# A change to a kernel

A Trainium2 kernel in raw Bass. Each change is traced through the code before it is run; then its result is given, and at the end why.

## The inputs

From the reference program:

~~~python
kernel_name = 'mk_gps_d1_gnn_r8_c30f04'
~~~

The reference program's inputs, by name, type and shape:

~~~text
x: float32 [1250, 512]
src: int32 [20000]
dst: int32 [20000]
L0_gnn_eps: float32 []
L0_gnn_W1: float32 [512, 1024]
L0_gnn_b1: float32 [1024]
L0_gnn_g1: float32 [1024]
L0_gnn_be1: float32 [1024]
L0_gnn_W2: float32 [1024, 512]
L0_gnn_b2: float32 [512]
L0_gnn_g2: float32 [512]
L0_gnn_be2: float32 [512]
L0_mix_Wq: float32 [512, 512]
L0_mix_bq: float32 [512]
L0_mix_Wk: float32 [512, 512]
L0_mix_bk: float32 [512]
L0_mix_Wv: float32 [512, 512]
L0_mix_bv: float32 [512]
L0_mix_Wp: float32 [512, 512]
L0_mix_bp: float32 [512]
L0_ffn_hash_proj: float32 [4, 512, 64]
L0_ffn_W1: float32 [64, 512, 256]
L0_ffn_W2: float32 [64, 256, 512]
~~~

## The kernel

This version passes the check below. Parts that the changes do not touch are left out, as marked.

~~~python
import concourse.bass as bass
from concourse import mybir
from contextlib import ExitStack
F32 = mybir.dt.float32
I32 = mybir.dt.int32
U32 = mybir.dt.uint32
BF16 = mybir.dt.bfloat16
F16 = mybir.dt.float16
F32R = mybir.dt.float32r
ALU = mybir.AluOpType
ACT = mybir.ActivationFunctionType
AX = mybir.AxisListType
N = 1250
NT = 10
D = 512
# ... lines 16 to 24 left out
NX, NY = 9, 6
# ... lines 26 to 28 left out
def rows(i):
    return min(128, N - 128 * i)
# ... lines 31 to 44 left out
def front_schedule():
# ... lines 46 to 63 left out
    for i in range(NT):
        k = begin + pair * i
        xt = k - (3.0 if i else 1.5)
# ... lines 67 to 121 left out
    for t in range(8):
        at(last + 4.4 + 2.6 * t, "w1h", t)
        at(last + 5.4 + 2.6 * t, "w1l", t)
# ... lines 125 to 146 stand in the diff
        for b in banks:
            filled[b] += 1
        plan[key] = [(b, filled[b]) for b in banks]
    mix, nb = 0, 0
    for step in order:
        kind = step[0]
        if kind == "xt":
# ... lines 154 to 172 left out
        elif kind in ("flag", "z"):
# ... lines 174 to 176 left out
        elif kind in ("m", "p"):
# ... lines 178 to 196 left out
    for step in expert_order():
# ... lines 198 to 200 left out
def expert_order():
    order = [("tr", 0)]
    for r in range(32):
        order += [("tr", r + 1)] if r + 1 < 32 else []
        order.append(("up", r))
        order += [("down", r - 1)] if r >= 2 else []
        order.append(("hid", r))
        order += [("down", 0)] if r == 0 else []
    return order + [("down", 31)]
def gnn_mix_moe(nc, x_in, edg_in, chk_in, low_in, w1g, w2g, wqkvp, hp_in, vec_in, brow_in, cst_in, we_in, out):
# ... lines 211 to 217 stand in the diff
        def sem(name):
            return ctx.enter_context(nc.semaphore("s_" + name))
        mm, transpose = nc.tensor.matmul, nc.tensor.transpose
        V, A, G = nc.vector, nc.scalar, nc.gpsimd
# ... lines 222 to 228 left out
        def big(first, size):
            return BIG1[:, first:first + size] if first < SPLIT else BIG2[:, first - SPLIT:first - SPLIT + size]
# ... lines 231 to 233 left out
        def by(ap, k):
            return ap.rearrange("p (k n) -> p k n", k=k)
        XA = sb("XA", [128, NT, D])
        CST = sb("CST", [128, 743])
        VEC = sb("VEC", [128, 45])
        XG4 = sb("XG4", [128, D])
        KSUM = sb("KSUM", [128, D])
        KVB = sb("KVB", [128, 4, 128])
        KSB = sb("KSB", [128, 4, 128])
# ... lines 243 to 250 left out
        ST = sb("ST", [128, NT, 6])
        MV = sb("MV", [128, NT, 2])
        RR = sb("RR", [128, NT])
        NM = sb("NM", [128, NT])
# ... lines 255 to 265 left out
        PS = ctx.enter_context(nc.psum_tensor("PS", [128, 8, 512], F32))
# ... lines 267 to 276 left out
        XT0, XN0, AT0, QT0, KK0, TM0, RW0, BR0, OH0 = 0, 10000, 20240, 27896, 32896, 34944, 36992, 41088, 42112
# ... lines 278 to 302 left out
        ZR = [XG4[:, 0:418], KVB[:, :, :].rearrange("p r e -> p (r e)")[:, 0:418], XG4[:, 0:418]]
        ML, MH = by(rounded(AT0, 2048), 4), by(rounded(AT0 + 2048, 2048), 4)
        MHf = MH.bitcast(F32)
        W1, W1L, W1H = by(big(XN0, 4096), 8), by(rounded(XN0, 4096), 8), by(rounded(XN0 + 4096, 4096), 8)
        W1Hf = W1H.bitcast(F32)
        W2, W2L, W2H = by(big(KK0, 4096), 8), by(rounded(KK0, 4096), 8), by(rounded(RW0, 4096), 8)
        W2Hf = W2H.bitcast(F32)
        H1AT = [QT0 + N * t for t in range(4)] + [AT0 + N * t for t in range(4)]
        H1, H1L = [big(a, N) for a in H1AT], [rounded(a, N) for a in H1AT]
        H1HAT = [AT0 + 4 * N, AT0 + 5 * N, BR0, BR0 + N, SPLIT - N, XN0, XN0 + 4096, XN0 + N]
# ... lines 313 to 319 stand in the diff
        OHW = big(TM0 + 512, 256)
# ... lines 321 to 334 stand in the diff
            return S1[:, off[0] - n:off[0]]
        IOTAQ = scr(64).bitcast(F16)
        BEFORE = scr(16).rearrange("p (a b) -> p a b", a=4)
        SAME = scr(20)
        MX, IR, RANK = scr(40), scr(40), scr(40)
        PICK = scr(80).rearrange("p (i k h) -> p i k h", i=NT, k=2)
        REST = scr(20)
        SEL = scr(10).bitcast(BF16)
# ... lines 343 to 348 stand in the diff
        OHE = RT[:, 0:640].bitcast(BF16).rearrange("p (i k e) -> p i k e", i=NT, k=2)
        PRD = RT[:, 640:1920].rearrange("p (i k e) -> p i k e", i=NT, k=2)
# ... lines 351 to 354 left out
        RT5 = [RT[:, q:q + D] for q in range(0, 4608, D)]
        XG = [TM2[:, 0, :], TM2[:, 1, :], TM2[:, 2, :], XG4[:, :], *RT5[0:NX - 4]]
        HG = S1[:, 900:1412].rearrange("p (s d) -> p s d", s=2)
# ... lines 358 to 366 stand in the diff
        HALVED = [NPR, 31]
        def slot(e):
            return e if e < NR else slot(2 * ((e - NR) // 2) + (e - NR) % 2)
        order = front_schedule()
        plan = bank_plan(order)
        ro = expert_order()
        def at_of(key):
            return plan[key][0]
        full = [sem(f"full{b}") for b in range(8)]
        moved = [sem(f"moved{b}") for b in range(8)]
        sd_row = [sem(f"d_row{i}") for i in range(NT)]
# ... lines 378 to 386 stand in the diff
         s_phi, s_ksum, s_g, s_ope, s_qr, s_qe, s_q, s_atr, s_agg, s_hth, s_htl, s_qz, s_qzl,
         s_kvt, s_mh) = (
# ... lines 389 to 400 stand in the diff
        EX = big(20240, 2048)
        L2 = big(22288, 20 * M2).rearrange("p (a q) -> p a q", a=20)
        R2F = big(24336, 20 * NEXP).rearrange("p (a e) -> p a e", a=20)
        V2 = big(26384, NEXP)[0:M2, :]
        V3 = big(26448, NEXP)[0:M2, :]
        T2 = big(26512, NEXP)[0:M2, :].bitcast(I32)
        S2 = big(26576, NEXP)[0:M2, :].bitcast(I32)
        IT, IS = big(26640, 1)[0:M2, :].bitcast(I32), big(26641, 1)[0:M2, :].bitcast(I32)
# ... lines 409 to 412 left out
        def stored(sems, last, n):
            return [(sems[q % n], 16 * (q // n + 1)) for q in range(max(0, last - n + 1), last + 1)]
# ... lines 415 to 419 left out
        def end_of_experts(eng):
# ... lines 421 to 423 left out
            for sm, value in stored(sd_ys, 31, NY):
                eng.wait_ge(sm, value)
        def tensor(pe):
# ... lines 427 to 435 left out
            for step in order:
# ... lines 437 to 470 left out
                elif kind == "ks":
                    b, use = bank(step)
                    pe.wait_ge(s_ksum, NT)
                    mm(PS[:, b, :], KVB[:, 0, :], KSUM[:, :], start=True, stop=True).then_inc(full[b], 1)
# ... lines 475 to 535 left out
                elif kind == "zb":
# ... lines 537 to 543 left out
                    for r in range(4):
                        b, use = plan[step][r]
                        g = slice(32 * r, 32 * r + 32)
                        mm(PS[:, b, 0:w], SELB[g, :], ZR[c][g, 0:w], start=True, stop=True).then_inc(full[b], 1)
# ... lines 548 to 563 left out
                elif kind == "m":
# ... lines 565 to 568 left out
                    mm(PS[:, b, :], KVB[:, r, :], WP[:, r, :], start=True, stop=True).then_inc(full[b], 1)
# ... lines 570 to 580 left out
            for t in range(8):
                for c, (o, w) in enumerate(CH):
                    b, use = bank(("h1", t, c))
                    if c == 0:
                        pe.wait_ge(s_w1s, t + 1)
# ... lines 586 to 600 left out
            for t in range(4):
                f = slice(128 * t, 128 * t + 128)
                for ks in (range(4), range(4, 8)):
                    for c, (o, w) in enumerate(CH):
# ... lines 605 to 607 left out
                        for k in ks:
                            if t == 0 and c == 0:
                                pe.wait_ge(s_w2s, k + 1)
                                pe.wait_ge(s_h1s, k + 1)
                            ins = products(PS[:, b, 0:w], W2H[:, k, f], W2L[:, k, f], H1H[k][:, o:o + w], H1L[k][:, o:o + w],
                                           k == 0, k == 7)
                        if ks[0] == 4:
                            ins.then_inc(full[b], 1)
                if t:
# ... lines 617 to 623 stand in the diff
                    ins.then_inc(full[b], 1)
            rows_of_x(3)
            for step in route_order():
                kind = step[0]
                if kind in ("lgp", "lgt"):
                    i, n, g = step[1], rows(step[1]), step[1] // 4
                    if kind == "lgp":
                        b, use = bank(("lg", i))
                        bh, uh = at_of("hpm")
                        pe.wait_ge(moved[bh], uh)
                    b, use = at_of(("lg", i))
# ... lines 635 to 641 stand in the diff
                    i, n, (b, use) = step[1], rows(step[1]), bank(step)
                    bx, ux = at_of(("xat", 3, i // 4))
                    pe.wait_ge(moved[bx], ux)
                    for k in range(4):
                        ins = transpose(PS[0:n, b, 128 * k:128 * k + 128], H2[:, k, 128 * i:128 * i + n], IDN)
                    ins.then_inc(full[b], 1)
            pe.wait_ge(s_pool, 3)
            pe.wait_ge(s_ohs, 2)
            b, use = bank("below0")
            mm(PS[:, b, 0:512], TRIB[:, :], OHS[:, 0:8, :], start=True, stop=False)
# ... lines 652 to 658 left out
            mm(PS[:, b, 64:128], ONEB[:, :], OHS[:, 0, :], start=False, stop=True).then_inc(full[b], 1)
            b, use = bank("slots")
            pe.wait_ge(s_par, 6)
            for j in range(20):
                if j % 10 == 0:
                    pe.wait_ge(s_lq, j // 10 + 1)
# ... lines 665 to 671 left out
            for step in ro:
# ... lines 673 to 675 left out
                if kind == "tr":
                    pe.wait_ge(sd_xg[r % NX], 16 * (r // NX + 1))
                    for k in range(4):
                        ins = transpose(PS[:, b, 128 * k:128 * k + 128], XG[r % NX][:, 128 * k:128 * k + 128], IDN)
                elif kind == "up":
                    bt, ut = at_of(("tr", r))
                    pe.wait_ge(moved[bt], ut)
                    if r in HALVED:
                        pe.wait_ge(sd_half, 32 * (HALVED.index(r) + 1))
# ... lines 685 to 711 left out
        def vector(dve):
            done = [0]
            def link(ins):
                done[0] += 1
                ins.then_inc(s_link, 1)
                dve.wait_ge(s_link, done[0])
# ... lines 718 to 720 left out
            dve.wait_ge(s_pool, 1)
            for step in order:
                kind = step[0]
                if kind == "prep" and step[1] == 0:
# ... lines 725 to 731 left out
                    V.scalar_tensor_tensor(KEYF, KBI, float(WIN), REL, ALU.mult, ALU.add).then_inc(s_key, 1)
# ... lines 733 to 797 left out
                elif kind == "ata":
# ... lines 799 to 802 left out
                    if g:
                        bp, up = at_of(("at", g - 1))
# ... lines 805 to 902 left out
            def norm(t, s, m, key, buf, gam, bet):
# ... lines 904 to 915 left out
                V.tensor_tensor(m[:, 7:8], bet, m[:, 6:7], ALU.subtract).then_inc(s_nb, 1)
            for t in range(8):
                if t >= 2:
                    dve.wait_ge(s_relu, t - 1)
# ... lines 920 to 925 left out
                V.tensor_tensor(W2L[:, t, :], W2[:, t, :], W2Hf[:, t, :], ALU.subtract).then_inc(s_w2s, 1)
                for q in ([t - 1] if t else []) + ([7] if t == 7 else []):
                    for c, (o, w) in enumerate(CH):
                        dve.wait_ge(s_h1h, 3 * q + c + 1)
                        ins = V.tensor_tensor(H1L[q][:, o:o + w], H1[q][:, o:o + w], H1Hf[q][:, o:o + w], ALU.subtract)
                    ins.then_inc(s_h1s, 1)
            def add_x(f):
                for g, (a, e) in enumerate(GROUPS):
# ... lines 934 to 936 left out
                    dve.wait_ge(s_relu, 9 + f if f < 3 else 12 + g)
                    V.tensor_tensor(H2[:, f, o:o + w], H2[:, f, o:o + w], PS[:, b, 0:w], ALU.add).then_inc(moved[b], 1)
            V.tensor_copy(TRIB[:, :], TRI).then_inc(s_ohs, 1)
# ... lines 940 to 947 left out
            for t in range(4):
                if t >= 2:
                    dve.wait_ge(s_relu, 8 + t - 1)
# ... lines 951 to 953 left out
                if t == 1:
                    b, use = at_of("hpm")
                    dve.wait_ge(full[b], use)
                    V.tensor_tensor(HP, HP, PS[:, b, 0:256].unsqueeze(1).broadcast_to([128, 4, 256]),
                                    ALU.subtract).then_inc(moved[b], 1)
            V.memset(LG[96:128, 36:40, :], 0.0).then_inc(s_lgz, 1)
            add_x(3)
            def pick():
# ... lines 962 to 974 left out
                V.scalar_tensor_tensor(SEL.rearrange("p (i k) -> p i k", i=NT), REST.rearrange("p (i k) -> p i k", i=NT), -1.0,
                                       VAL.unsqueeze(2).broadcast_to([128, NT, 2]), ALU.mult, ALU.add).then_inc(s_sel, 1)
                dve.wait_ge(s_sel, 1)
# ... lines 978 to 982 left out
                V.tensor_tensor(OHS, OHE[:, :, 0, :], OHE[:, :, 1, :], ALU.add).then_inc(s_ohs, 1)
                link(V.tensor_copy(SELI, SEL))
                V.tensor_scalar(ODDI, SELI, 1, None, ALU.bitwise_and).then_inc(s_sel, 1)
                dve.wait_ge(s_sel, 2)
                V.tensor_scalar(SELI, SELI, 1, None, ALU.arith_shift_right).then_inc(s_sel, 1)
                pairs = SEL.rearrange("p (i k) -> p i k", i=NT)
                V.tensor_tensor(SAME.rearrange("p (i k) -> p i k", i=NT)[:, :, 1:2], pairs[:, :, 0:1], pairs[:, :, 1:2],
                                ALU.is_equal).then_inc(s_sel, 1)
                dve.wait_ge(s_sel, 3)
                link(V.tensor_copy(PAIR, SELI))
                V.tensor_tensor(RP, IOTA[:, 0:32].unsqueeze(1).broadcast_to([128, 20, 32]),
                                PAIR.unsqueeze(2).broadcast_to([128, 20, 32]), ALU.is_equal).then_inc(s_sel, 1)
            for step in route_order():
                kind = step[0]
                if kind == "am":
# ... lines 998 to 1002 left out
                    link(V.tensor_reduce(MX[:, m].unsqueeze(2), LG[:, m, :], AX.X, ALU.max))
                    eq = EQB[:, 0:4 * (e - a), :]
# ... lines 1005 to 1024 stand in the diff
                b, use = at_of(f"below{q}")
                before = PS[:, b, 0:64 * (e - i)].rearrange("p (i e) -> p i e", e=NEXP).unsqueeze(2).broadcast_to(
                    [128, e - i, 2, NEXP])
                dve.wait_ge(full[b], use)
                V.tensor_tensor(PRD[:, i:e, :, :], OHE[:, i:e, :, :], before, ALU.mult).then_inc(moved[b], 1)
                dve.wait_ge(moved[b], use)
            link(V.tensor_reduce(RAW.unsqueeze(2), PRD.rearrange("p i k e -> p (i k) e"), AX.X, ALU.add))
            dve.wait_ge(s_par, 4)
            link(V.tensor_tensor(QS, RAW, SIGN, ALU.mult))
            link(V.tensor_tensor(QP, QS, BASE, ALU.add))
            for h in range(2):
                hs = slice(10 * h, 10 * h + 10)
                V.tensor_tensor(LQ[:, hs, :], IOTAQ.unsqueeze(1).broadcast_to([128, 10, 128]),
                                QP[:, hs].unsqueeze(2).broadcast_to([128, 10, 128]), ALU.is_equal).then_inc(s_lq, 1)
# ... lines 1039 to 1042 left out
            link(V.tensor_scalar(VIDX[:, 1, :], PS[:, b, 0:32], 0.5, 8192.0, ALU.is_lt, ALU.mult))
            V.scalar_tensor_tensor(SCIDX[:, :], PS[:, b, 0:32], -1.0, VIDX[:, 1, :], ALU.add, ALU.add).then_inc(moved[b], 1)
            dve.wait_ge(moved[b], use)
            V.tensor_scalar(TIDX[:, :], SCIDX[:, :], 1, None, ALU.arith_shift_right).then_inc(s_tidx, 1)
            b, use = at_of("most")
            dve.wait_ge(full[b], use)
# ... lines 1049 to 1054 stand in the diff
                    dve.wait_ge(full[b], use)
                    if r >= 2:
# ... lines 1057 to 1062 stand in the diff
                        dve.wait_ge(sd_ys[r % NY], 16 * (r // NY))
                    V.tensor_copy(YS[r % NY], PS[:, b, :]).then_inc(moved[b], 1)
            end_of_experts(dve)
# ... lines 1066 to 1076 stand in the diff
            act.dma_start(CST[:, :], cst_in[:, 0:743]).then_inc(sd_cst, 16)
            act.dma_start(WK, wqkvp[0].rearrange("(k p) n -> p k n", p=128)).then_inc(sd_w["k"], 16)
            act.dma_start(VEC[:, :], vec_in[:, :]).then_inc(sd_vec, 16)
# ... lines 1080 to 1084 left out
            for step in order:
                kind = step[0]
                if kind == "sq":
                    q = slice(*BATCH[step[1]])
                    act.wait_ge(s_st, BATCH[step[1]][1])
                    if step[1] == 0:
                        act.wait_ge(s_pool, 2)
                    A.activation(RR[:, q], MV[:, q, 1], ACT.Sqrt, bias=EPS[:, 0:1]).then_inc(s_sq, 1)
                elif kind == "xn":
                    i, n = step[1], rows(step[1])
                    act.wait_ge(s_rr, 1 + sum(i >= b for _, b in BATCH[:-1]))
                    A.activation(XN[0:n, i, :], XA[0:n, i, :], ACT.Identity, bias=NM[0:n, i:i + 1],
                                 scale=RR[0:n, i:i + 1]).then_inc(s_xn, 1)
                elif kind == "xtc":
# ... lines 1099 to 1101 left out
                    A.copy(XT[:, :, 128 * i:128 * i + n], pv).then_inc(moved[b], 1)
                elif kind == "xh":
                    i, n = step[1], rows(step[1])
                    act.wait_ge(s_xn, i + 1)
                    A.copy(XNH[0:n, i, :], XN[0:n, i, :]).then_inc(s_xh, 1)
                elif kind == "oh" and SRC_ON_ACT[step[1]]:
# ... lines 1108 to 1122 left out
                    A.activation(SRCOH[:, g % OHG, 0:m, :], DIF[:, d0:d0 + m, :], ACT.Relu, bias=ONE,
                                 scale=-1.0).then_inc(s_soa, 1)
                elif kind == "kexp":
# ... lines 1126 to 1130 left out
                    A.activation(w, u, ACT.Relu, bias=ONE[0:n, :], scale=-1.0).then_inc(s_kr, 1)
                    act.wait_ge(s_kr, i + 1)
                    A.activation(w, w, ACT.Exp, scale=-1.0).then_inc(s_ke, 1)
                elif kind == "gts":
                    for k in range(4):
# ... lines 1136 to 1139 left out
                        A.copy(GTS[:, k, :], PS[:, b, :]).then_inc(moved[b], 1)
                elif kind == "qact":
# ... lines 1142 to 1151 left out
                    A.activation(e1, PS[:, b, 0:w], ACT.Relu, bias=NBQ[:, r:r + 1], scale=-1.0).then_inc(s_qr, 1)
                    A.activation(QT[:, r, o:o + w], PS[:, b, 0:w], ACT.Identity, bias=BQ1[:, r:r + 1]).then_inc(moved[b], 1)
                    act.wait_ge(s_qr, m + 1)
                    A.activation(e1, e1, ACT.Exp, scale=-1.0).then_inc(s_qe, 1)
                elif kind == "conv":
# ... lines 1157 to 1163 left out
                    A.copy(ATR[j % 3][:, 0:w], AT16[:, i, o:o + w]).then_inc(s_atr, 1)
                elif kind == "qzh":
# ... lines 1166 to 1168 left out
                    A.copy(QZH[:, r, o:o + w], QT[:, r, o:o + w]).then_inc(s_qz, 1)
                elif kind == "hth":
# ... lines 1171 to 1173 left out
                    A.copy(HTH[:, f, o:o + w], XT[:, f, o:o + w]).then_inc(s_hth, 1)
                elif kind == "mh":
                    r, (b, use) = step[1], at_of(("m", step[1]))
                    act.wait_ge(full[b], use)
                    A.copy(MH[:, r, :], PS[:, b, :]).then_inc(s_mh, 1)
                elif kind == "w1h":
# ... lines 1180 to 1182 left out
                    A.copy(W1H[:, t, :], W1[:, t, :]).then_inc(s_w1h, 1)
            def norm(t, m, buf):
                act.wait_ge(s_nv, t + 1)
                A.activation(m[:, 3:4], m[:, 2:3], ACT.Sqrt).then_inc(s_ns, 1)
                act.wait_ge(s_nb, t + 1)
                for a, e in GROUPS if t == 11 else [(0, NT)]:
                    part = buf[:, 128 * a:min(128 * e, N)]
                    A.activation(part, part, ACT.Relu, bias=m[:, 7:8], scale=m[:, 5:6]).then_inc(s_relu, 1)
            for t in range(8):
                for c, (o, w) in enumerate(CH):
                    b, use = at_of(("h1", t, c))
                    act.wait_ge(full[b], use)
                    A.activation(H1[t][:, o:o + w], PS[:, b, 0:w], ACT.Identity, bias=b1[:, t:t + 1]).then_inc(moved[b], 1)
                norm(t, BMV[:, t % 2, :], H1[t])
                for q in ([t - 1] if t else []) + ([7] if t == 7 else []):
                    act.wait_ge(s_relu, q + 1)
# ... lines 1199 to 1201 left out
                    for c, (o, w) in enumerate(CH):
                        A.copy(H1H[q][:, o:o + w], H1[q][:, o:o + w]).then_inc(s_h1h, 1)
            for t in range(4):
                for c, (o, w) in enumerate(CH):
                    b, use = at_of(("h2", t, c))
                    act.wait_ge(full[b], use)
                    A.activation(H2[:, t, o:o + w], PS[:, b, 0:w], ACT.Identity, bias=b2[:, t:t + 1]).then_inc(moved[b], 1)
                norm(8 + t, BMV[:, t % 2, :], H2[:, t, :])
            for step in route_order():
                kind = step[0]
                if kind == "lgc":
                    i, n, (b, use) = step[1], rows(step[1]), at_of(("lg", step[1]))
# ... lines 1214 to 1239 stand in the diff
                if kind == "tr":
                    act.wait_ge(full[b], use)
                    if r >= 2:
                        bu, uu = at_of(("up", r - 2))
                        act.wait_ge(full[bu], uu)
                    A.copy(XTT[s][:, :], PS[:, b, :]).then_inc(moved[b], 1)
                elif kind == "up":
                    act.wait_ge(full[b], use)
# ... lines 1248 to 1254 stand in the diff
                full_act(act)
            for i in range(NT):
# ... lines 1257 to 1264 stand in the diff
            G.memset(MV[:, :, :], 1.0).then_inc(s_pool, 1)
            G.memset(big(AT0, 6390), 0.0)
            G.memset(EPS[:, :], 1e-5).then_inc(s_pool, 1)
            G.memset(ONEB[:, :], 1.0).then_inc(s_pool, 1)
            G.memset(KVB[:, 0, :], 1.0).then_inc(s_pool, 1)
            for step in order:
                kind = step[0]
                if kind == "phi":
                    i, n = step[1], rows(step[1])
                    u = PHI[i % 4][0:n, :]
                    pool.wait_ge(s_phi, i + 1)
                    if i == 0:
                        G.tensor_copy(KSUM[:, :], u).then_inc(s_ksum, 1)
                    else:
                        pool.wait_ge(s_ksum, i)
                        G.tensor_tensor(KSUM[0:n, :], KSUM[0:n, :], u, ALU.add).then_inc(s_ksum, 1)
                elif kind == "wide":
                    pool.wait_ge(s_key, NKEY["flag"])
                    far = pool.value_load(FLAGI[0:1, 0:1], min_val=0, max_val=2000)
                    with pool.If(far >= WIN):
                        wide_pool(pool)
# ... lines 1286 to 1292 stand in the diff
                                     bounds_check=N - 1, oob_is_err=False).then_inc(sd_xg[r % NX], 16)
            def scatter_pair(r):
                b, use = at_of(("down", r))
                pool.wait_ge(moved[b], use)
                G.indirect_dma_start(out=y_d[:, :], out_offset=bass.IndirectOffsetOnAxis(ap=SCIDX[:, r:r + 1], axis=0),
# ... lines 1298 to 1300 left out
            def chain(ins):
                step[0] += 1
                ins.then_inc(s_par, 1)
                pool.wait_ge(s_par, step[0])
            pool.wait_ge(s_sel, 4)
            chain(G.tensor_copy(ODD, ODDI))
            chain(G.tensor_scalar(SIGN, ODD, -2.0, 1.0, ALU.mult, ALU.add))
            chain(G.tensor_tensor(BASE, SAME, SIGN, ALU.mult))
            chain(G.tensor_tensor(BASE, BASE, ODD, ALU.subtract))
            pool.wait_ge(s_sel, 5)
# ... lines 1311 to 1318 stand in the diff
                gather_pair(r)
            b, use = at_of("slots")
            pool.wait_ge(moved[b], use)
            pool.wait_ge(sd_yz, 16 * 20)
            for r in range(32):
# ... lines 1324 to 1329 stand in the diff
            scatter_pair(31)
            end_of_experts(pool)
            most = pool.value_load(FLAGI[0:1, 1:2], min_val=0, max_val=2 * N)
            with pool.If(most >= 64):
                full_pool(pool)
        def sync(sp):
            def load_expert(e):
                sp.dma_start(ring[slot(e)], we_in[e]).then_inc(sd_we[e // 2 % NPR], 16)
            def load_half(e, h):
                sp.dma_start(ring[slot(e)][:, 1024 * h:1024 * h + 1024],
                             we_in[e][:, 1024 * h:1024 * h + 1024]).then_inc(sd_we[e // 2 % NPR] if h else sd_half, 16)
            sp.dma_start(EDG[:, :, :], edg_in.rearrange("p (a t) -> p a t", a=2)).then_inc(sd_edg, 16)
            sp.dma_start(CHK[:, 0:2, :], chk_in.rearrange("p (a t) -> p a t", a=2)).then_inc(sd_edg, 16)
            for i in range(NT):
                n = rows(i)
                sp.dma_start(XA[0:n, i, :], x_in[128 * i:128 * i + n, :]).then_inc(sd_row[i], 16)
                if i == 2:
                    sp.dma_start(LOROW[:, :], low_in[:, 0:NG]).then_inc(sd_edg, 16)
                    sp.dma_start(FRWi, low_in[:, NG:NG + ET]).then_inc(sd_edg, 16)
            sp.wait_ge(s_q, 12)
            sp.dma_start(WV, wqkvp[1].rearrange("(k p) n -> p k n", p=128)).then_inc(sd_w["v"], 16)
            sp.wait_ge(s_key, NKEY["flag"])
            for b, use in plan["agg", 2]:
                sp.wait_ge(full[b], use)
# ... lines 1354 to 1356 left out
            sp.dma_start(big(XN0, 4096), w1g[:, :]).then_inc(sd_w1, 16)
            b, use = at_of(("kvt",))
            sp.wait_ge(full[b], use)
            sp.dma_start(W2, w2g.rearrange("(k p) n -> p k n", p=128)).then_inc(sd_w2, 16)
            sp.wait_ge(s_pool, 5)
            for i in range(20):
                n = min(128, 2 * N - 128 * i)
                sp.dma_start(y_d[128 * i:128 * i + n, :], ZERO[0:n, :]).then_inc(sd_yz, 16)
            b, use = at_of(("h1", 7, 2))
            sp.wait_ge(full[b], use)
            sp.dma_start(HP, hp_in.rearrange("(k p) n -> p k n", p=128)).then_inc(sd_hp, 16)
            load_expert(0)
            load_expert(1)
            b, use = at_of(("h2", 3, 2))
# ... lines 1371 to 1382 stand in the diff
                if r == NPR:
                    b, use = at_of(("up", 0))
                    sp.wait_ge(full[b], use)
                    load_half(2 * r, 0)
                    load_half(2 * r + 1, 0)
                b, use = at_of(("down", r - NPR))
                sp.wait_ge(full[b], use)
# ... lines 1390 to 1395 left out
                    load_expert(2 * r + 1)
            b, use = at_of(("down", 26))
# ... lines 1398 to 1404 stand in the diff
                full_sp(sp)
            for i in range(NT):
                n = rows(i)
                sp.dma_start(YL[0:n, i, :, :], yv[128 * i:128 * i + n, :, :]).then_inc(sd_row[i], 16)
        def wide_dve(eng):
            n = [0]
            def link(ins):
                n[0] += 1
                ins.then_inc(ra["dve"], 1)
                eng.wait_ge(ra["dve"], n[0])
            for i in range(NT):
                m = rows(i)
                V.tensor_tensor(XNF[0:m, i, :], XNLf[0:m, i, :], XNHf[0:m, i, :], ALU.add).then_inc(ra["x"], 1)
            for i in range(NT):
# ... lines 1419 to 1421 left out
                V.tensor_scalar(XT[:, :, 128 * i:128 * i + m], pv, OPE[:, 0:1], None, ALU.mult).then_inc(ra["u"], 1)
            eng.wait_ge(ra["u"], NT)
            with eng.Fori(0, ET) as i:
                n[0] = 0
                link(V.tensor_copy(DC[:, 0:1], DSTC[:, bass.ds(i, 1)]))
                V.tensor_copy(IC[:, 0:1], SRCC[:, bass.ds(i, 1)]).then_inc(ra["idx"], 1)
                for q in range(5):
# ... lines 1429 to 1431 left out
                    if q == 4:
                        eng.sem_clear(ra["sum"])
                    win = XT[:, :, 250 * q:250 * q + 250].rearrange("p (b f) w -> p b f w", b=2)
                    add = PS[:, 4:6, 0:500].rearrange("p b (f w) -> p b f w", f=2)
                    link(V.tensor_tensor(win, add, win, ALU.add))
                eng.sem_clear(ra["dve"])
            n[0] = 0
            link(V.tensor_copy(HTH, XT))
            V.tensor_tensor(HTL, XT, HTHf, ALU.subtract).then_inc(ra["end"], 1)
            eng.sem_clear(ra["dve"])
        def wide_sp(eng):
# ... lines 1443 to 1447 left out
            eng.wait_ge(ra["end"], 1)
        def wide_pool(eng):
            eng.wait_ge(ra["s"], 16 * NT)
            with eng.Fori(0, ET):
                eng.wait_ge(ra["idx"], 1)
                eng.sem_clear(ra["idx"])
                G.indirect_dma_start(out=GXW, out_offset=None, in_=xn_d[:, :],
                                     in_offset=bass.IndirectOffsetOnAxis(ap=IC[:, 0:1], axis=0)).then_inc(fu["xg"], 16)
                eng.drain().then_inc(ra["row"], 1)
        def wide_pe(eng):
# ... lines 1458 to 1466 left out
            with eng.Fori(0, ET):
                eng.wait_ge(ra["row"], 1)
                eng.sem_clear(ra["row"])
                for q in range(5):
                    eng.wait_ge(ra["one"], q + 1)
                    if q == 4:
                        eng.sem_clear(ra["one"])
# ... lines 1474 to 1477 left out
            eng.wait_ge(ra["end"], 1)
        def take(eng, name, value):
            eng.wait_ge(fu[name], value)
            eng.sem_clear(fu[name])
        def full_dve(eng):
            n = [0]
            def link(ins):
                n[0] += 1
                ins.then_inc(fu["dve"], 1)
                eng.wait_ge(fu["dve"], n[0])
# ... lines 1488 to 1493 left out
            V.memset(DC[:, 0:1], 0.0).then_inc(fu["tab"], 1)
# ... lines 1495 to 1498 left out
            link(V.tensor_scalar(T2, T2, 1, None, ALU.arith_shift_right))
            link(V.tensor_scalar(V3, V2, 0.5, 8192.0, ALU.is_lt, ALU.mult))
            link(V.scalar_tensor_tensor(V3, V2, -1.0, V3, ALU.add, ALU.add))
            link(V.tensor_copy(S2, V3))
            eng.sem_clear(fu["dve"])
            with eng.Fori(0, NEXP) as e:
                n[0] = 0
                link(V.tensor_copy(IT, T2[:, bass.ds(e, 1)]))
                link(V.tensor_copy(IS, S2[:, bass.ds(e, 1)]))
# ... lines 1508 to 1513 stand in the diff
                take(eng, "down", 1)
                V.tensor_copy(YS[0][0:M2, :], PS[0:M2, 4, :]).then_inc(fu["yc"], 1)
                take(eng, "sc", 1)
            V.memset(DC[:, 1:2], 0.0).then_inc(fu["end"], 1)
        def full_pool(eng):
            with eng.Fori(0, NEXP):
                take(eng, "idx", 1)
                G.indirect_dma_start(out=XG[0][0:M2, :], out_offset=None, in_=xx_d[:, :],
                                     in_offset=bass.IndirectOffsetOnAxis(ap=IT, axis=0)).then_inc(fu["xg"], 16)
                eng.drain().then_inc(fu["row"], 1)
                take(eng, "yc", 1)
                G.indirect_dma_start(out=y_d[:, :], out_offset=bass.IndirectOffsetOnAxis(ap=IS, axis=0),
                                     in_=YS[0][0:M2, :], in_offset=None, bounds_check=2 * N - 1,
                                     oob_is_err=False).then_inc(fu["ys"], 16)
                eng.drain().then_inc(fu["sc"], 1)
        def full_sp(eng):
            with eng.Fori(0, NEXP) as e:
                take(eng, "load", 1)
                eng.dma_start(EX[:, :], we_in[bass.ds(e, 1), :, :].rearrange("a p n -> (a p) n")).then_inc(fu["w"], 16)
            take(eng, "end", 1)
        def full_act(eng):
            with eng.Fori(0, NEXP):
                take(eng, "gelu", 1)
                A.activation(HT[:, 0, 0:2 * M2], PS[:, 2, 0:2 * M2], ACT.Gelu).then_inc(fu["hid"], 1)
        def full_pe(eng):
            take(eng, "tab", 1)
            for j in range(20):
# ... lines 1541 to 1547 stand in the diff
                last.then_inc(fu["xt"], 1)
                take(eng, "xc", 1)
                take(eng, "w", 16)
                for f2 in range(2):
                    for k in range(4):
                        last = mm(PS[:, 2, M2 * f2:M2 * f2 + M2], EX[:, 256 * k + 128 * f2:256 * k + 128 * f2 + 128],
                                  XTT[0][:, 128 * k:128 * k + M2], start=(k == 0), stop=(k == 3))
                last.then_inc(fu["gelu"], 1)
                take(eng, "hid", 1)
# ... lines 1557 to 1559 left out
                last.then_inc(fu["down"], 1)
# ... lines 1561 to 1583 left out
def kernel(**inputs):
# ... lines 1585 to 1620 left out
    ins, args = {}, []
    for name, a in arrays.items():
        a = np.ascontiguousarray(a)
        ins[f"in_{name}"] = a
        args.append(nc.dram_tensor(f"in_{name}", a.shape, _mybir.dt.from_np(a.dtype), kind="ExternalInput").ap())
# ... lines 1626 to 1629 left out
~~~

## The check

Each version is built for the chip and then run in the instruction-level simulator with its race detector on. The run must end, and the outputs must be finite and agree with the reference within bounds. A version can fail by a data race, a semaphore race, a deadlock, NaN or inf, wrong values, a read of memory that it has not written, or a refusal by the build. The simulator fills memory that was never written with NaN and refuses most reads of bytes that still belong to an earlier tile. The race detector takes semaphore waits and drains, with what follows from them, as order. Queue order serves between TensorE's matmuls and transposes, except in the row-tile case below; on another engine it does not order a compute instruction's write after an earlier compute instruction's read, whatever the distance. It also counts as data races, when nothing orders them, two engines on one PSUM bank and 32-partition quadrant, reads included; two matmuls from different row tiles of one tiling mode into one bank and quadrant; and two Pool instructions in which different Q7 cores both read or both write the same 16 partitions, the cores being counted from each operand's start partition. A wait on an engine's compute instruction covers its earlier compute instructions. Most reads of SBUF or PSUM bytes last written under another tensor's name are refused, padding included.

## Change 1, to the kernel above

~~~diff
--- before.py
+++ after.py
@@ -125,22 +125,16 @@
     return [step for _, _, step in sorted(due)]
 GROUPS = [(0, 4), (4, 8), (8, NT)]
 ARGMAX = [(0, 6), (6, NT)]
-STATS = [(0, 6), (6, NT)]
 def route_order():
     order = [("lgp", i) for i in range(5)]
-    for i in range(6):
-        order += [("rt", i), ("lgt", i)] if i < 5 else [("lgp", i), ("lgt", i), ("rt", i)]
-        order += [("lgc", i), ("xac", i), ("sta", i)]
-    order += [("rv", 0), ("am", 0)]
-    for i in (6, 7):
+    for i in range(NT):
+        order += [("lgp", i)] if i >= 5 else []
+        order += [("lgt", i), ("lgc", i)]
+        order += [("am", 0)] if i == 5 else []
+    order.append(("am", 1))
+    for i in range(NT):
         order += [("rt", i), ("xac", i)]
-    for i in range(6, NT):
-        order += [("lgp", i), ("lgt", i), ("lgc", i)]
-    order += [("rs", 0), ("sta", 6), ("sta", 7), ("am", 1)] + [("nrm", i) for i in range(4)]
-    for i in (8, 9):
-        order += [("rt", i), ("xac", i)]
-    order += [("pick",), ("nrm", 4), ("nrm", 5), ("sta", 8), ("sta", 9), ("rv", 1), ("rs", 1)]
-    return order + [("nrm", i) for i in range(6, NT)]
+    return order + [("pick",)]
 def bank_plan(order):
     filled, plan = [0] * 8, {}
     def fill(key, *banks):
@@ -211,7 +205,6 @@
     xn_d = nc.dram_tensor("xn_rows", [N, D], F32, kind="Internal").ap()
     xx_d = nc.dram_tensor("xx_rows", [N, D], F32, kind="Internal").ap()
     y_d = nc.dram_tensor("y_rows", [2 * N, D], F32, kind="Internal").ap()
-    xa_d = nc.dram_tensor("xa_rows", [8 * 128, D], F32, kind="Internal").ap()
     with ExitStack() as ctx:
         def sb(name, shape, dt=F32):
             return ctx.enter_context(nc.sbuf_tensor(name, shape, dt))
@@ -313,7 +306,8 @@
         H1H = [rounded(a, N) for a in H1HAT]
         H1Hf = [a.bitcast(F32) for a in H1H]
         H2 = by(big(XT0, 5000), 4)
-        HP = by(big(XT0 + 5000, 1024), 4)
+        HPX = by(big(XT0 + 5000, 1028), 4)
+        HP = HPX[:, :, 0:256]
         ZERO = KVB[:, :, :].rearrange("p r e -> p (r e)")
         XNF = XN
         GXW = big(TM0, 512)
@@ -321,14 +315,13 @@
         IOTAW = IOTA[:, 0:250]
         TM2 = by(big(40720, 2048), 4)
         RB = big(42768, 1152)
-        XX = [TM2[:, 0, :], XG4[:, :], *(a[:, :, :].rearrange("p r e -> p (r e)") for a in (KSB, KVB))]
         RT = big(XT0, 4608)
         LG = big(41232, 2560).rearrange("p (a e) -> p a e", a=4 * NT)
         WIN1, WIN2 = (big(43792 + 160 * q, 160).rearrange("p (i a b) -> p i a b", i=NT, a=4) for q in range(2))
         IOTB, REV = big(44112, 32).bitcast(BF16), big(44144, 32).bitcast(BF16)
         AHL = big(44176, 20).bitcast(BF16)
         AHI, ALO = AHL[:, 0:20], AHL[:, 20:40]
-        S1 = big(18312, 1928)
+        S1 = big(18316, 1924)
         off = [0]
         def scr(n):
             off[0] += n
@@ -343,6 +336,10 @@
         SELI, ODDI = scr(20).bitcast(I32), scr(20).bitcast(I32)
         ODD, SIGN, BASE, PAIR = scr(20), scr(20), scr(20), scr(20)
         RAW, POSf, QS = scr(20), scr(20), scr(20)
+        NM2, RSTD, VHX = scr(NT), scr(32), scr(32)
+        BSX = scr(12).rearrange("p (j a) -> p j a", j=2)
+        MVX = scr(4).rearrange("p (j a) -> p j a", j=2)
+        SHX, NWT = scr(2).bitcast(I32), scr(2)
         QP = scr(10).bitcast(F16)
         OHS = scr(320).bitcast(BF16).rearrange("p (i e) -> p i e", i=NT)
         EQB = scr(768).bitcast(BF16).rearrange("p (a e) -> p a e", e=NEXP)
@@ -358,9 +355,9 @@
         HT = TM2[:, 3, :].rearrange("p (s d) -> p s d", s=2)
         XTT = [a[:, :, :].rearrange("p r e -> p (r e)") for a in (KSB, KVB)]
         YS = [RB[:, 0:512], RB[:, 512:1024], *RT5[NX - 4:NX + NY - 6]]
-        YL = big(6024, 10240).rearrange("p (i a d) -> p i a d", i=NT, a=2)
+        YL = big(6028, 10240).rearrange("p (i a d) -> p i a d", i=NT, a=2)
         yv = y_d.rearrange("(t a) d -> t a d", a=2)
-        ring = [big(q, 2048) for q in [6024, 16264, *range(8072, 14217, 2048), *range(20240, 38673, 2048)]]
+        ring = [big(q, 2048) for q in [6028, 16268, *range(8076, 14221, 2048), *range(20240, 38673, 2048)]]
         ring += [XA[:, 4 * q:4 * q + 4, :].rearrange("p i d -> p (i d)") for q in range(2)]
         NR = len(ring)
         NPR = NR // 2
@@ -378,9 +375,8 @@
         sd_edg, sd_cst, sd_vec, sd_brow, sd_w1, sd_hp, sd_w2, sd_yz, sd_out = (
             sem("d_" + n) for n in ("edg", "cst", "vec", "brow", "w1", "hp", "w2", "yz", "out"))
         sd_w = {n: sem("d_w" + n) for n in "kvqp"}
-        sd_xxs = [sem(f"d_xxs{q}") for q in range(4)]
         sd_we = [sem(f"d_we{q}") for q in range(NPR)]
-        sd_half, sd_xas, sd_xal = sem("d_half"), sem("d_xas"), sem("d_xal")
+        sd_half, sd_xx, sd_xal = sem("d_half"), sem("d_xx"), sem("d_xal")
         sd_xg = [sem(f"d_xg{q}") for q in range(NX)]
         sd_ys = [sem(f"d_ys{q}") for q in range(NY)]
         (s_pool, s_key, s_dif, s_oh, s_soa, s_sod, s_koh, s_st, s_sq, s_rr, s_xn, s_xh, s_xl, s_res0, s_kr, s_ke,
@@ -389,12 +385,12 @@
             sem(n) for n in ("pool", "key", "dif", "oh", "soa", "sod", "koh", "st", "sq", "rr", "xn", "xh", "xl", "res0",
                              "kr", "ke", "phi", "ksum", "g", "ope", "qr", "qe", "q", "atr",
                              "agg", "hth", "htl", "qz", "qzl", "kvt", "mh"))
-        (s_link, s_w1h, s_w1s, s_w2s, s_nv, s_ns, s_nb, s_relu, s_h1h, s_h1s, s_rv, s_rs, s_nrm, s_nrm2, s_sel, s_par, s_lgz, s_ohs, s_lq,
+        (s_link, s_w1h, s_w1s, s_w2s, s_nv, s_ns, s_nb, s_relu, s_h1h, s_h1s, s_xst, s_rstd, s_nm, s_sel, s_par, s_lgz, s_ohs, s_lq,
          s_tidx, s_res, s_most) = (
-            sem(n) for n in ("link", "w1h", "w1s", "w2s", "nv", "ns", "nb", "relu", "h1h", "h1s", "rv", "rs", "nrm", "nrm2", "sel",
+            sem(n) for n in ("link", "w1h", "w1s", "w2s", "nv", "ns", "nb", "relu", "h1h", "h1s", "xst", "rstd", "nm", "sel",
                              "par", "lgz", "ohs", "lq", "tidx", "res", "most"))
         fu = {n: sem("fu_" + n) for n in
-              ("load", "idx", "w", "row", "xt", "xc", "up", "gelu", "down", "yc", "sc", "xg", "ys", "hid", "dve", "tab", "end")}
+              ("load", "idx", "w", "row", "xt", "xc", "up", "gelu", "down", "yc", "sc", "xg", "ys", "hid", "dve", "tab", "end", "nrm")}
         ra = {n: sem("ra_" + n) for n in ("one", "sum", "end", "x", "t", "u", "s")}
         ra.update({n: fu[n] for n in ("idx", "row", "dve")})
         M2 = CAP - 64
@@ -617,7 +613,7 @@
                     rows_of_x(t - 1)
                 if t == 1:
                     pe.wait_ge(sd_hp, 16)
-                    pe.wait_ge(s_pool, 6)
+                    pe.wait_ge(s_pool, 7)
                     b, use = bank("hpm")
                     for k in range(4):
                         ins = mm(PS[:, b, 0:256], XG4[:, 0:128], HP[:, k, :], start=(k == 0), stop=(k == 3))
@@ -635,7 +631,7 @@
                     for t in range(3) if kind == "lgp" else (3,):
                         bx, ux = at_of(("xat", t, g))
                         pe.wait_ge(moved[bx], ux)
-                        ins = mm(PS[0:n, b, 0:256], H2[:, t, 128 * i:128 * i + n], HP[:, t, :], start=(t == 0), stop=(t == 3))
+                        ins = mm(PS[0:n, b, 0:257], H2[:, t, 128 * i:128 * i + n], HPX[:, t, :], start=(t == 0), stop=(t == 3))
                     if kind == "lgt":
                         ins.then_inc(full[b], 1)
                 elif kind == "rt":
@@ -1005,20 +1001,6 @@
                     link(V.tensor_tensor(eq, LG[:, m, :], MX[:, m].unsqueeze(2).broadcast_to(wide), ALU.is_equal))
                     link(V.tensor_tensor(eq, eq, REV.unsqueeze(1).broadcast_to(wide), ALU.mult))
                     link(V.tensor_reduce(IR[:, m].unsqueeze(2), eq, AX.X, ALU.max))
-                elif kind == "sta":
-                    i, n, (b, use) = step[1], rows(step[1]), at_of(("rt", step[1]))
-                    dve.wait_ge(moved[b], use)
-                    link(V.bn_stats(ST[0:n, i, :], XA[0:n, i, :]))
-                    V.bn_aggr(MV[0:n, i, :], ST[0:n, i, :]).then_inc(s_st, 1)
-                elif kind == "rv":
-                    a, e = STATS[step[1]]
-                    dve.wait_ge(s_st, NT + e)
-                    V.tensor_scalar(RR[:, a:e], MV[:, a:e, 1], 1e-5, None, ALU.add).then_inc(s_rv, 1)
-                elif kind == "rs":
-                    a, e = STATS[step[1]]
-                    dve.wait_ge(s_rs, step[1] + 1)
-                    link(V.reciprocal(RR[:, a:e], RR[:, a:e]))
-                    V.scalar_tensor_tensor(NM[:, a:e], MV[:, a:e, 0], -1.0, RR[:, a:e], ALU.mult, ALU.mult).then_inc(s_nrm, 1)
                 elif kind == "pick":
                     pick()
             for q, (i, e) in enumerate(((0, 8), (8, NT))):
@@ -1049,6 +1031,29 @@
             V.tensor_reduce(FLAG[0:1, 1:2], PS[0:1, b, 0:128], AX.X, ALU.max).then_inc(moved[b], 1)
             dve.wait_ge(moved[b], use)
             V.tensor_copy(FLAGI[0:1, 1:2], FLAG[0:1, 1:2]).then_inc(s_res, 1)
+            def spread(p):
+                for j in range(2):
+                    r = 2 * p + j
+                    dve.wait_ge(sd_xg[r % NX], 16 * (r // NX + 1))
+                    V.bn_stats(BSX[:, j, :], XG[r % NX]).then_inc(s_xst, 1)
+                    dve.wait_ge(s_xst, r + 1)
+                    ins = V.bn_aggr(MVX[:, j, :], BSX[:, j, :])
+                link(ins)
+                link(V.tensor_scalar(VHX[:, 2 * p:2 * p + 2], MVX[:, :, 1], 1e-5, 0.5, ALU.add, ALU.mult))
+            def root(p):
+                v, y = VHX[:, 2 * p:2 * p + 2], RSTD[:, 2 * p:2 * p + 2]
+                link(V.tensor_scalar(SHX, v.bitcast(I32), 1, None, ALU.arith_shift_right))
+                link(V.tensor_scalar(y.bitcast(I32), SHX, -1.0, float(0x5f3759df - 2 ** 22 - 2 ** 31), ALU.mult, ALU.add))
+                for q in range(3):
+                    link(V.tensor_tensor(NWT, y, y, ALU.mult))
+                    link(V.tensor_tensor(NWT, NWT, v, ALU.mult))
+                    ins = V.scalar_tensor_tensor(y, NWT, 1.5, y, ALU.subtract, ALU.mult)
+                    if q < 2:
+                        link(ins)
+                ins.then_inc(s_rstd, 1)
+            spread(0)
+            root(0)
+            spread(1)
             for step in ro:
                 kind, r, (b, use) = step[0], step[1], at_of(step)
                 if kind == "hid":
@@ -1057,6 +1062,10 @@
                         bd, ud = at_of(("down", r - 2))
                         dve.wait_ge(full[bd], ud)
                     V.tensor_copy(HT[:, r % 2, :], PS[:, b, 0:256]).then_inc(moved[b], 1)
+                    if r % 2 == 0 and r // 2 + 1 < 16:
+                        root(r // 2 + 1)
+                    elif r % 2 == 1 and r // 2 + 2 < 16:
+                        spread(r // 2 + 2)
                 elif kind == "down":
                     dve.wait_ge(full[b], use)
                     if r >= NY:
@@ -1066,11 +1075,14 @@
             most = dve.value_load(FLAGI[0:1, 1:2], min_val=0, max_val=2 * N)
             with dve.If(most >= 64):
                 full_dve(dve)
+            dve.wait_ge(s_nm, NT)
+            link(V.tensor_scalar(NM2, NM[:, :], -2.0, None, ALU.mult))
             for i in range(NT):
                 n = rows(i)
                 dve.wait_ge(sd_row[i], 32)
                 dve.wait_ge(sd_xal, 32)
-                link(V.tensor_tensor(YL[0:n, i, 0, :], YL[0:n, i, 0, :], YL[0:n, i, 1, :], ALU.add))
+                link(V.scalar_tensor_tensor(YL[0:n, i, 0, :], YL[0:n, i, 0, :], NM2[0:n, i:i + 1], YL[0:n, i, 1, :], ALU.add,
+                                            ALU.add))
                 V.scalar_tensor_tensor(YL[0:n, i, 0, :], YL[0:n, i, 0, :], 0.5, XA[0:n, i, :], ALU.mult,
                                        ALU.add).then_inc(s_res, 1)
         def scalar(act):
@@ -1214,26 +1226,15 @@
                     if i == NT - 1:
                         act.wait_ge(s_lgz, 1)
                     act.wait_ge(full[b], use)
+                    A.copy(NM[0:n, i:i + 1], PS[0:n, b, 256:257]).then_inc(s_nm, 1)
                     A.copy(LG[0:n, 4 * i:4 * i + 4, :].rearrange("p h e -> p (h e)"), PS[0:n, b, 0:256]).then_inc(moved[b], 1)
                 elif kind == "xac":
                     i, n, (b, use) = step[1], rows(step[1]), at_of(("rt", step[1]))
                     act.wait_ge(full[b], use)
-                    A.copy(XA[0:n, i, :], PS[0:n, b, :]).then_inc(moved[b], 1)
-                elif kind == "rs":
-                    a, e = STATS[step[1]]
-                    act.wait_ge(s_rv, step[1] + 1)
-                    A.activation(RR[:, a:e], RR[:, a:e], ACT.Sqrt).then_inc(s_rs, 1)
-                elif kind == "nrm":
-                    i, n = step[1], rows(step[1])
-                    if i == 0:
-                        act.wait_ge(sd_yz, 16 * 20)
-                    act.wait_ge(s_nrm, 1 + (i >= STATS[0][1]))
-                    if i >= 4:
-                        act.wait_ge(sd_xxs[i % 4], 16 * (i // 4))
-                    A.activation(XX[i % 4][0:n, :], XA[0:n, i, :], ACT.Identity, bias=NM[0:n, i:i + 1],
-                                 scale=RR[0:n, i:i + 1]).then_inc(s_nrm2, 1)
-                    act.wait_ge(s_nrm2, i + 1)
-                    act.dma_start(xx_d[128 * i:128 * i + n, :], XX[i % 4][0:n, :]).then_inc(sd_xxs[i % 4], 16)
+                    act.wait_ge(s_nm, NT)
+                    A.activation(XA[0:n, i, :], PS[0:n, b, :], ACT.Identity, bias=NM[0:n, i:i + 1]).then_inc(moved[b], 1)
+                    act.wait_ge(moved[b], use)
+                    act.dma_start(xx_d[128 * i:128 * i + n, :], XA[0:n, i, :]).then_inc(sd_xx, 16)
             for step in ro:
                 kind, r, (b, use) = step[0], step[1], at_of(step)
                 s = r % 2
@@ -1248,7 +1249,8 @@
                     if r >= 2:
                         bh, uh = at_of(("hid", r - 2))
                         act.wait_ge(full[bh], uh)
-                    A.activation(HG[:, s, :], PS[:, b, 0:256], ACT.Gelu).then_inc(moved[b], 1)
+                    act.wait_ge(s_rstd, r // 2 + 1)
+                    A.activation(HG[:, s, :], PS[:, b, 0:256], ACT.Gelu, scale=RSTD[:, r:r + 1]).then_inc(moved[b], 1)
             end_of_experts(act)
             most = act.value_load(FLAGI[0:1, 1:2], min_val=0, max_val=2 * N)
             with act.If(most >= 64):
@@ -1257,8 +1259,7 @@
                 n = rows(i)
                 act.wait_ge(s_res, 1 + i + 1)
                 act.dma_start(out[128 * i:128 * i + n, :], YL[0:n, i, 0, :]).then_inc(sd_out, 16)
-            for sm, value in stored(sd_xxs, NT - 1, 4):
-                act.wait_ge(sm, value)
+            act.wait_ge(sd_xx, 16 * NT)
             act.wait_ge(sd_yz, 16 * 20)
             act.wait_ge(sd_out, 16 * NT)
         def gpsimd(pool):
@@ -1286,7 +1287,11 @@
             b, use = at_of(("m", 3))
             pool.wait_ge(full[b], use)
             G.memset(ZERO, 0.0).then_inc(s_pool, 1)
+            G.memset(XG4[:, 128:512], 0.0)
             G.memset(XG4[:, 0:128], 1.0 / D).then_inc(s_pool, 1)
+            b, use = at_of(("h1", 7, 2))
+            pool.wait_ge(full[b], use)
+            G.memset(HPX[:, :, 256:257], -1.0 / D).then_inc(s_pool, 1)
             def gather_pair(r):
                 G.indirect_dma_start(out=XG[r % NX], out_offset=None, in_=xx_d[:, :],
                                      in_offset=bass.IndirectOffsetOnAxis(ap=TIDX[:, r:r + 1], axis=0),
@@ -1311,8 +1316,7 @@
             chain(G.tensor_tensor(RPH, RP, AHI.unsqueeze(2).broadcast_to([128, 20, 32]), ALU.mult))
             chain(G.tensor_tensor(RPL, RP, ALO.unsqueeze(2).broadcast_to([128, 20, 32]), ALU.mult))
             pool.wait_ge(s_tidx, 1)
-            for sm, value in stored(sd_xxs, NT - 1, 4):
-                pool.wait_ge(sm, value)
+            pool.wait_ge(sd_xx, 16 * NT)
             b, use = at_of("slots")
             pool.wait_ge(full[b], use)
             for r in range(NX):
@@ -1324,6 +1328,7 @@
                 if r + NX < 32:
                     b, use = at_of(("tr", r))
                     pool.wait_ge(full[b], use)
+                    pool.wait_ge(s_xst, r + 1)
                     gather_pair(r + NX)
                 if r != 1:
                     scatter_pair(max(r - 1, 0))
@@ -1371,12 +1376,9 @@
             sp.wait_ge(full[b], use)
             for e in range(2, NR - 2):
                 load_expert(e)
-            for i in range(8):
-                b, use = at_of(("rt", i))
-                sp.wait_ge(moved[b], use)
-                sp.dma_start(xa_d[128 * i:128 * i + 128, :], XA[:, i, :]).then_inc(sd_xas, 16)
-            sp.wait_ge(sd_xas, 16 * 8)
-            sp.wait_ge(s_nrm2, 8)
+            sp.wait_ge(sd_xx, 16 * NT)
+            for q in range(2):
+                sp.wait_ge(sd_xg[q], 16)
             load_expert(NR - 2)
             load_expert(NR - 1)
             for r in range(NPR, 32):
@@ -1398,7 +1400,7 @@
             sp.wait_ge(full[b], use)
             for q in range(2):
                 sp.dma_start(XA[:, 4 * q:4 * q + 4, :],
-                             xa_d[512 * q:512 * q + 512, :].rearrange("(i p) d -> p i d", p=128)).then_inc(sd_xal, 16)
+                             xx_d[512 * q:512 * q + 512, :].rearrange("(i p) d -> p i d", p=128)).then_inc(sd_xal, 16)
             end_of_experts(sp)
             most = sp.value_load(FLAGI[0:1, 1:2], min_val=0, max_val=2 * N)
             with sp.If(most >= 64):
@@ -1508,6 +1510,19 @@
                 eng.sem_clear(fu["dve"])
                 V.memset(DC[:, 0:1], 0.0).then_inc(fu["load"], 1)
                 V.memset(DC[:, 1:2], 0.0).then_inc(fu["idx"], 1)
+                take(eng, "row", 1)
+                link(V.bn_stats(BSX[0:M2, 0, :], XG[0][0:M2, :]))
+                link(V.bn_aggr(MVX[0:M2, 0, :], BSX[0:M2, 0, :]))
+                v, y, sh, t = VHX[0:M2, 0:1], RSTD[0:M2, 0:1], SHX[0:M2, 0:1], NWT[0:M2, 0:1]
+                link(V.tensor_scalar(v, MVX[0:M2, 0, 1:2], 1e-5, 0.5, ALU.add, ALU.mult))
+                link(V.tensor_scalar(sh, v.bitcast(I32), 1, None, ALU.arith_shift_right))
+                link(V.tensor_scalar(y.bitcast(I32), sh, -1.0, float(0x5f3759df - 2 ** 22 - 2 ** 31), ALU.mult, ALU.add))
+                for q in range(3):
+                    link(V.tensor_tensor(t, y, y, ALU.mult))
+                    link(V.tensor_tensor(t, t, v, ALU.mult))
+                    link(V.scalar_tensor_tensor(y, t, 1.5, y, ALU.subtract, ALU.mult))
+                eng.sem_clear(fu["dve"])
+                V.tensor_scalar(XG[0][0:M2, :], XG[0][0:M2, :], y, None, ALU.mult).then_inc(fu["nrm"], 1)
                 take(eng, "xt", 1)
                 V.tensor_copy(XTT[0][:, :].rearrange("p (k n) -> p k n", k=4)[:, :, 0:M2],
                               PS[:, 0, :].rearrange("p (k n) -> p k n", k=4)[:, :, 0:M2]).then_inc(fu["xc"], 1)
@@ -1541,7 +1556,7 @@
                 last = mm(PS[0:M2, 0, 0:NEXP], L2[:, j, :], R2F[:, j, :], start=(j == 0), stop=(j == 19))
             last.then_inc(fu["up"], 1)
             with eng.Fori(0, NEXP):
-                take(eng, "row", 1)
+                take(eng, "nrm", 1)
                 for k in range(4):
                     last = nc.tensor.transpose(PS[:, 0, 128 * k:128 * k + M2], XG[0][0:M2, 128 * k:128 * k + 128],
                                                IDN[0:M2, 0:M2])
~~~

### Trace

1. Hunks in order.
- `route_order`: all logits first, then `rt`/`xac`, then `pick`; kinds `sta`, `rv`, `rs`, `nrm` go.
- `xa_d` goes.
- `HP` becomes the first 256 columns of `HPX` (row 257, columns 5000..6028).
- `XX` goes. S1 moves to 18316, size 1924. New scratch: NM2, RSTD, VHX, BSX, MVX, SHX, NWT.
- `YL` and the ring slots below 20240 move by 4.
- Semaphores: `sd_xx` replaces `sd_xxs`/`sd_xas`; s_xst, s_rstd, s_nm and fu["nrm"] are added.
- PE: `s_pool` 7, and a 257-column logits matmul.
- DVE: stat steps go; `spread`/`root` added; the final sum uses NM2.
- ACT: NM from PSUM column 256, centred XA, DMA to xx_d, Gelu scale RSTD; `act.wait_ge(sd_yz, 16 * 20)` at `nrm` 0 disappears.
- Pool: memsets of XG4[:,128:512] and HPX column 256; s_xst before a gather.
- SP: waits sd_xx and sd_xg[0..1]; reloads XA from xx_d.
- Full path: normalises XG[0] before its transpose.

2. Scratch sum. 64+16+20+120+80+20+10 = 330. SELI/ODDI 40, four more 80, three more 60: 510. New: 10+32+32+12+4+2+2 = 94, so 604. QP reaches 614, OHS 614..934, EQB 934..1702, within 1924. Lines 351 to 354 are left out, so further scratch is unseen. The base fits: 18316+1924 = 20240; ring slot 16268+2048 = 18316; 14220+2048 = 16268.

3. HG is `S1[:, 900:1412]`, and OHS now reaches 934. Can Gelu 0 overwrite one-hots still needed? The printed OHS readers are the PE `below` matmuls, ahead of the `ro` loop. ACT waits `full[b]` of up 0, a later PE instruction, which covers them. RSTD and VHX (520..584) lie below 900. No clash.

4. Mean column. `HPX[:, :, 256:257]` is memset to -1/D after full of ("h1",7,2), the same gate as the HP load, on disjoint bytes. Pool increments run 5 (ZERO), 6 (XG4), 7 (HPX), and PE waits 7 before `hpm`, ahead of any logits. The output is 257 fp32, under one bank's 512. NM[0:n,i] = -mean. ACT waits `s_nm` at NT before using it as bias, and DVE waits the same before NM2. The result is 0.5*(y0+y1-2NM)+(x+NM) = x+0.5(y0+y1). Correct.

5. Square root. v = (var+eps)/2, and the shift gives bits(var)/2 - 2^22. The constant is 1597463007-4194304-2147483648 = -554214945; less about 528 million it stays inside int32. The result is the usual estimate with its sign bit set. `(t - 1.5)*y` flips the sign each time: minus, plus, minus, plus after three. Fp32 rounding of the integer by some tens only affects the seed. RSTD is positive and Newton-accurate.

6. Order inside `spread`/`root`. r=0: bn_stats raises s_xst to 1, the wait is for 1, then bn_aggr; r=1 reaches 2, then a link. BSX is rewritten only after that link. The last op of `root` is unlinked, but the next NWT write follows a link on a later DVE instruction, which covers it. Roots: 0 up front, then hid 0, 2, ..., 28 give 1..15. Gelu r=2 needs s_rstd 2 from hid 0; r=31 needs 16 from hid 28. Spreads: 0 and 1 up front, hid 1 gives 2, hid 27 gives 15. Rows 30 and 31 are gathered at Pool trips 21 and 22, which need s_xst 22 and 23 (spreads 10 and 11, after hid 17 and 19) and scatters up to 20. No cycle.

7. Stale XG rows. An out-of-bounds index leaves a gather row unwritten, so what does bn_stats read? XG4 is zeroed by Pool in 128:512 and holds 1/D below. TM2[:,0] is 40720..41232: W2H covers up to 41088 and H1H[2] the rest, all partitions. TM2 1 and 2 sit in LG, and the rest in RT, which was H2 and then held OHE, PRD and LQ. Variance is finite and eps guards zero. The existing transposes read the same rows.

8. xx_d and XA. ACT waits `moved[b]` before each DMA; Pool and SP wait `sd_xx` at 160, the full sum, so sharing one semaphore is sound. SP loads experts into XA only after that wait. SP's sd_xg[q] wait of 16 can be met only by gather q: gather q+9 waits tr q, whose PE wait already needed 16.

9. The removed wait. `nrm` 0 held `act.wait_ge(sd_yz, 16 * 20)`. What did it protect? `ZERO = KVB[:, :, :]...` is the source of `sp.dma_start(y_d[...], ZERO[0:n, :]).then_inc(sd_yz, 16)`, twenty DMAs. ACT wrote XX[3]=KVB afterwards, and later `XTT = [... for a in (KSB, KVB)]`. XX is gone, but XTT[1] is still KVB, written at tr 1 by `A.copy(XTT[s][:, :], PS[:, b, :])` with s=1.

10. Does another chain order the DMA reads before that copy? ACT waits full of tr 1. PE waits `sd_xg[1]` at 16. Gather 1 sits in the `range(NX)` loop, before `pool.wait_ge(sd_yz, 16 * 20)`; Pool waited s_tidx, sd_xx and full of slots just before it. sd_xx comes from ACT DMAs with no sd_yz wait. The printed DVE and PE parts have none either; a few of their lines are left out. SP issues the zero stores and never waits sd_yz before the HP load. PE waits `sd_hp`, a later DMA of the same queue. The Trainium skill (DMA: Bandwidth & Descriptors) says completion is not FIFO per issuing engine and names the completion semaphore as the ordering an author has. Within one ring it grants that earlier reads have finished, but the stated detector counts semaphore waits and drains, not DMA queue order. So the SP reads of KVB and the ACT write of KVB at tr 1 are unordered.

11. Remaining places. In the full path, row is taken by DVE and nrm by PE. The logits banks keep a `moved` increment after both ACT reads, so the NM copy is covered.

12. Weighing. Arithmetic, the counts outside the full path and space close as far as printed. The one open access is ACT's tr 1 write into KVB against the ZERO stores, whose only guard before tr 1 was removed. It is a missing order on every schedule, although in time the stores probably finish long before. The forecast is a reported data race; the doubt is a left-out wait, or credit given to queue order through sd_hp.

Verdict before the run: it fails with a data race (chance of passing: 24 in 100).

### Result

The version passed the check.

## Why change 1 passed

A near version produced NaN or inf:

~~~text
NonfiniteError: XG4 has 4794 nan elements, 7.3150634765625%
~~~

From that version to this one:

~~~diff
--- before.py
+++ after.py
@@ -1288,4 +1288,5 @@
             pool.wait_ge(full[b], use)
             G.memset(ZERO, 0.0).then_inc(s_pool, 1)
+            G.memset(XG4[:, 128:512], 0.0)
             G.memset(XG4[:, 0:128], 1.0 / D).then_inc(s_pool, 1)
             b, use = at_of(("h1", 7, 2))
~~~

The riskiest read is the fourth gather's row buffer. `XG` places `XG4[:, :]` at index 3, and a gather leaves the row of an out-of-range index unwritten. `bn_stats` and the PE transposes then read the whole row.

Before change 1, `XX` included `XG4[:, :]`, and the `nrm` steps wrote full 512-column rows into it. The change removes that writer. Among the printed lines, `ZR` uses only `XG4[:, 0:418]` and Pool sets `XG4[:, 0:128]`. Columns 418 to 511, 94 of them, have no printed writer before the gather.

`G.memset(XG4[:, 128:512], 0.0)` closes the gap. The next memset, of columns 0 to 127, carries the `s_pool` increment, and a wait on it covers the earlier Pool instruction.

The near version lacks exactly that memset. Its message, "XG4 has 4794 nan elements", fits: 4794 = 51 × 94, likely 51 rows that gather 3 left unwritten. The message does not name the reading instruction. The rule that unwritten memory holds NaN comes from the check's description.

The trace in hindsight. Step 9 is right about what the lost `act.wait_ge(sd_yz, 16 * 20)` protected. Step 10 went wrong by concluding that no order is left. It found the answer, `pe.wait_ge(sd_hp, 16)`, and dismissed it on the assumption that the detector ignores queue order between DMAs.

The ZERO stores and the HP load are both issued by SP. HP has 128 partitions outermost, so by the DMA page it runs on all 16 engines. That page says that within one queue of one SDMA engine a later descriptor's completion guarantees that earlier ones have finished reading. The ACT copy into KVB at `tr` 1 follows PE work behind that wait, so these reads are over on the chip. That the detector credits the same chain is likely; the pass shows only that it found no race.

Step 12's "missing order on every schedule" falls with it. Step 7 did visit the real risk and closed it with the right memset, but did not count the 94 columns that depend on it.

To carry over. When a change removes a buffer's full-width writer, count the columns the remaining writers cover before a gather that may skip rows. When a wait on DMA reads goes, check whether a later DMA on the same queue, covering the same engines, is still waited for.
